# A change to a kernel

A Trainium2 kernel in raw Bass. Each change is traced through the code before it is run; then its result is given, and at the end why.

## The inputs

From the reference program:

~~~python
kernel_name = 'mk_metaformer_d4_conv_nchw256_r4_406051'
~~~

The reference program's inputs, by name, type and shape:

~~~text
x: float32 [8, 64, 16, 16]
L0_conv_Wq: float32 [64, 64]
L0_conv_bq: float32 [64]
L0_conv_Wk: float32 [64, 64]
L0_conv_bk: float32 [64]
L0_conv_Wv: float32 [128, 64]
L0_conv_bv: float32 [128]
L0_conv_Wf: float32 [64, 64]
L0_conv_bf: float32 [64]
L0_conv_bn_gamma: float32 [64]
L0_conv_bn_beta: float32 [64]
L0_conv_bn_mean: float32 [64]
L0_conv_bn_var: float32 [64]
L0_ffn_router_w: float32 [8, 64]
L0_ffn_w1: float32 [8, 64, 64]
L0_ffn_b1: float32 [8, 64]
L0_ffn_w2: float32 [8, 64, 64]
L0_ffn_b2: float32 [8, 64]
L1_conv_qkv_w: float32 [192, 64]
L1_conv_qkv_b: float32 [192]
L1_conv_fc_w: float32 [4, 4]
L1_conv_fc_b: float32 [4]
L1_conv_ln_g: float32 [16]
L1_conv_ln_b: float32 [16]
L1_conv_proj_w: float32 [64, 64]
L1_conv_proj_b: float32 [64]
L1_ffn_gate_w: float32 [64, 16]
L1_ffn_gate_b: float32 [16]
L1_ffn_w1: float32 [16, 64, 128]
L1_ffn_w2: float32 [16, 64, 128]
L1_ffn_w3: float32 [16, 128, 64]
L2_conv_phi_w: float32 [24, 256]
L2_conv_phi_b: float32 [24]
L2_conv_rms_w: float32 [256]
L2_conv_alpha_pre: float32 [1]
L2_conv_alpha_post: float32 [1]
L2_conv_alpha_res: float32 [1]
L2_conv_conv_w: float32 [64, 64, 3, 3]
L2_conv_conv_b: float32 [64]
L2_ffn_router_w: float32 [8, 64]
L2_ffn_w1: float32 [8, 64, 64]
L2_ffn_b1: float32 [8, 64]
L2_ffn_w2: float32 [8, 64, 64]
L2_ffn_b2: float32 [8, 64]
L3_conv_codebook: float32 [256, 64]
L3_ffn_gate_w: float32 [64, 8]
L3_ffn_gate_b: float32 [8]
L3_ffn_W1: float32 [8, 64, 128]
L3_ffn_b1: float32 [8, 128]
L3_ffn_W2: float32 [8, 128, 64]
L3_ffn_b2: float32 [8, 64]
~~~

## The kernel

This version passes the check below. Parts that the changes do not touch are left out, as marked.

~~~python
import concourse.bass as bass
from concourse import mybir
from contextlib import ExitStack
B, C, H, W = 8, 64, 16, 16
P = 128
NT = B * H * W // P
HALF = NT // 2
NPIX = H * W
DILS = (1, 2, 4, 8)
PADX = 8
CODES = 256
EPS_C, EPS_T = 1e-6, 1e-5
MOE = [dict(E=8, D2=64, act="gelu", skip=True, norm=True, swiglu=False),
       dict(E=16, D2=128, act="silu", skip=False, norm=True, swiglu=True),
       dict(E=8, D2=64, act="gelu", skip=True, norm=True, swiglu=False),
       dict(E=8, D2=128, act="gelu", skip=False, norm=False, swiglu=False)]
PACKS = {
# ... lines 18 to 21 left out
    "c1": [("xR", P, NT * C)],
    "r": [("rw0", P, 8), ("rw1", P, 16), ("rw2", P, 8), ("rw3", P, 8), ("gb1", P, 16), ("gb3", P, 8),
          ("b1_0", P, 4), ("b1_2", P, 4), ("b1_3", P, 8), ("b2_0", 16, 64), ("b2_2", 16, 64), ("b2_3", 16, 64),
          ("rank8", P, 8), ("rank16", P, 16)],
    "l1": [("qkvw", P, 192), ("qkvb", P, 192), ("shift", P, 8 * P), ("fcrep", P, 4), ("fcb", P, 64), ("fcmask", P, 64),
# ... lines 27 to 35 stand in the diff
WSCALE = 64.0
# ... lines 37 to 50 stand in the diff
    at, where = 0, {}
    for name, rows, cols in spec:
        where[name] = (at, rows, cols)
        at += cols
    return where, at
def metaformer(nc: bass.Bass, dram, codebook, out):
# ... lines 57 to 59 left out
    AX = mybir.AxisListType.X
    ctx = ExitStack()
    with ctx:
# ... lines 63 to 66 left out
        packs, K = {}, {}
        kvx_mem = sb("kvx_mem", [P, 3 * (NT + 2 * PADX) * 2 * C])
        staged_at = NT * 256
        for pk, spec in PACKS.items():
# ... lines 71 to 79 left out
        packs["half"] = sb("pack_half", [P, width], fp16)[:, :]
        for name, (at, rows, cols) in where.items():
            K[name] = packs["half"][0:rows, at:at + cols]
        WH, WL = {}, {}
# ... lines 84 to 87 left out
        res = sb("res", [P, NT, C])
        base = sb("base", [P, NT, C])
# ... lines 90 to 95 left out
        veps = sb("veps", [P, 64])
        rstd = sb("rstd", [P, 64])
# ... lines 98 to 100 left out
        big = sb("big", [P, 2 * 2304])
# ... lines 102 to 125 left out
        mix = sb("mix", [64 * 2, 64])
        projs = sb("projs", [P, 64])
# ... lines 128 to 136 left out
        phig = sb("phig", [64, 24, 4])
        phis = sb("phis", [64, 24])
# ... lines 139 to 155 left out
        o2 = sb("o2", [P, NT, 16])
        rm = [sb(f"rm{i}", [P, NT]) for i in range(6)]
        c2 = sb("c2", [P, NT, 32], fp16)
# ... lines 159 to 170 stand in the diff
        loaded = {pk: sem("loaded_" + pk) for pk in packs}
        S = {n: sem(n) for n in (
            "vec_step src_ready high_ready low_ready halves_T chan_act chan_vec weight_scaled weight_high weight_low_pool weight_low_vec "
# ... lines 174 to 180 stand in the diff
            "ce_ready post_ready bias_added conv_out conv_scaled conv_added cb_sq norm_out norm_set z_squared zz_ready dot_out nd_ready max_ready idx_ready gathered0 gathered1 gathered2 gathered3 stored").split()}
        block = ctx.enter_context(nc.Block())
        chunks = 4
        SPL = ["ln0", "ln1", "ln2", "stk", "fln", "ln3", "ln4", "ln5", "ln6", "ln7"]
        TRN = [x for x in SPL if x != "ln4"]
        units = [m["E"] * m["D2"] // P for m in MOE]
        first_unit = [chunks * sum(units[:m]) for m in range(4)]
        def spreads(m):
            return chunks * sum(units[a] for a in SPREAD if a < m)
        def added_before(m):
            return chunks * sum(units[a] for a in DIRECT if a < m)
# ... lines 192 to 198 stand in the diff
        SUMMED_BY_TENSOR = 0
        SHIFTS = [(i, r) for r in (0, 2) for i in range(4)]
        slots = [big[:, 768 * n:768 * n + 768] for n in range(6)] + \
                [pool_prod[:, 768 * n:768 * n + 768] for n in range(3)]
        logit_slots = [slots[4 + n % 4] for n in range(4)] + slots[0:4] + [slots[4 + n % 4] for n in range(4)]
        def taps(r, i, a, c0, c1):
            first = kvx[:, r, PADX - DILS[i]:PADX - DILS[i] + NT, a, c0:c1]
# ... lines 206 to 209 left out
        def _(sp):
            for pk in ("x", "r", "m1", "l2", "m3"):
                sp.dma_start(packs[pk], dram[pk]).then_inc(loaded[pk], 16)
            for c in range(chunks):
                sp.wait_ge(S["out_added"], added_before(3) + units[3] * (c + 1))
                t = slice(4 * c, 4 * c + 4)
                sp.dma_start(out[:, t, :], res[:, t, :]).then_inc(S["stored"], 16)
            sp.wait_ge(S["stored"], 16 * chunks)
        @block.gpsimd
        def _(pool):
# ... lines 220 to 231 stand in the diff
                                                       ALU.subtract)
                    last.then_inc(S["weight_low_pool"], 1)
            nc.gpsimd.memset(zrow[:, :], 0.0).then_inc(S["consts_set"], 1)
            nc.gpsimd.memset(probe[:, :], 0.0).then_inc(S["consts_set"], 1)
            nc.gpsimd.memset(minus[:, :], -WSCALE / 2).then_inc(S["consts_set"], 1)
            scale_weights(["wqkv"])
# ... lines 238 to 246 stand in the diff
            def unit_lows(m):
# ... lines 248 to 254 stand in the diff
                pool.wait_ge(S["routed"], 1)
# ... lines 256 to 266 stand in the diff
                    .then_inc(S["pads_set"], 1)
            unit_lows(1)
            nc.gpsimd.tensor_tensor(cb2, K["cbT"], K["cbT"], ALU.mult).then_inc(S["cb_sq"], 1)
            pool.wait_ge(S["post_ready"], 1)
            nc.gpsimd.tensor_tensor(base[:, :, :], res[:, :, :],
                                    cbs[:, :].unsqueeze(1).broadcast_to([P, NT, C]), ALU.add)\
                .then_inc(S["bias_added"], 1)
            pool.wait_ge(S["bias_added"], 1)
# ... lines 275 to 281 stand in the diff
                    out=zq[:, x, :], out_offset=None, in_=codebook,
                    in_offset=bass.IndirectOffsetOnAxis(ap=ix8[:, x, 0:1], axis=0))\
                    .then_inc(S[f"gathered{x // 4}"], 16)
# ... lines 285 to 291 stand in the diff
                nc.scalar.activation(xt[:, 4 * c:4 * c + 4, 0, :], src[:, 4 * c:4 * c + 4, :], ACT.Copy)\
                    .then_inc(S["high_ready"], 1)
            def split(name, between=None):
                src = {"stk": stk, "fln": fx}.get(name, xn)
                for c in range(2 if name in AFTER_MOE else 0, chunks):
                    high(name, c, src)
                if between:
                    between()
                if name in TRN:
# ... lines 301 to 306 stand in the diff
            def moe(m):
                cfg = MOE[m]
                E = cfg["E"]
                for h in range(2):
                    act.wait_ge(S["sub_ready"], 2 * m + h + 1)
                    t = slice(HALF * h, HALF * h + HALF)
                    nc.scalar.activation(rp[:, t, 0:E], rl[:, t, 0:E], ACT.Exp).then_inc(S["exp_ready"], 1)
                load_table(ACT.Silu if cfg["swiglu"] else ACT.Gelu)
                if m in SPREAD:
                    act.wait_ge(S["comb_T"], 2 * SPREAD.index(m) + 1)
                    nc.scalar.activation(cT[0:2 * E, 0:1024], bank[4][0:2 * E, :].bitcast(fp16), ACT.Copy)\
                        .then_inc(S["comb_act"], 1)
                N = chunks * units[m]
                if m == 3:
                    for k in range(N):
                        n = first_unit[m] + k
                        act.wait_ge(S["h_out"], n + 1)
                        if n >= DEPTH:
                            act.wait_ge(S["second_out"], n - DEPTH + 1)
                        for dst, done in ((g, "act_out"), (gh, "unit_high")):
                            nc.scalar.activation(dst[:, n % DEPTH, :], bank[k % 4][:, :], ACT.Gelu,
# ... lines 328 to 333 stand in the diff
                        high(f"ln{2 * m + 2}", 0)
                        high(f"ln{2 * m + 2}", 1)
                    if k < N:
# ... lines 337 to 360 stand in the diff
                nc.scalar.activation(big[:, 256 * n:256 * n + 256].rearrange("p (t c) -> p t c", c=P),
                                     qkv[:, 2 * n:2 * n + 2, 0:P], ACT.Square).then_inc(S["sq_ready"], 1)
            weight_high("wqkv")
# ... lines 364 to 377 left out
            for j in range(4):
                nc.scalar.activation(eg[:, j, :], bank[2 + j // 2][:, 256 * (j % 2):256 * (j % 2) + 256], ACT.Exp,
                                     bias=small[:, 4 + j:5 + j], scale=1.0 / 128,
# ... lines 381 to 387 stand in the diff
            split("ln2")
            for n, (i, r) in enumerate(SHIFTS):
                act.wait_ge(S["shift_out"], n + 1)
                for kv in range(2):
                    nc.scalar.activation(kvx[:, r, PADX:PADX + NT, kv, 16 * i:16 * i + 16],
                                         bank[4 + n % 4][:, :].rearrange("p (x a c) -> p x a c", a=2, c=16)[:, :, kv, :],
                                         ACT.Copy).then_inc(S["shift_in"], 1)
# ... lines 395 to 408 left out
            for x in range(NT):
                if x == 8:
                    act.wait_ge(S["cz_ready"], 1)
                    nc.scalar.activation(hx[:, 8:24], co[:, 8:24], ACT.Exp).then_inc(S["ce_ready"], 1)
                    nc.scalar.activation(hx[:, 0:8], co[:, 0:8], ACT.Exp, scale=-1.0).then_inc(S["ce_ready"], 1)
                act.wait_ge(S["stack_T"], x + 1)
                nc.scalar.activation(stack[:, :, x, :], bank[2 + x % 4][:, 0:3 * P].rearrange("p (r t) -> p r t", r=3),
                                     ACT.Copy).then_inc(S["stack_act"], 1)
            act.wait_ge(S["post_ready"], 1)
            for h in range(2):
                act.wait_ge(S["conv_out"], h + 1)
                nc.scalar.activation(fx[:, 8 * h:8 * h + 8, :], bank[h][:, :].rearrange("p (x c) -> p x c", c=C),
                                     ACT.Copy, scale=sc[:, 5:6]).then_inc(S["conv_scaled"], 1)
# ... lines 422 to 438 left out
        def _(dve):
            V = nc.vector
            steps = [0]
            def seq(ins):
                steps[0] += 1
                ins.then_inc(S["vec_step"], 1)
                dve.wait_ge(S["vec_step"], steps[0])
            def bc(ap, n):
                return ap.unsqueeze(len(ap.shape)).broadcast_to(list(ap.shape) + [n])
            def row(ap, n):
                return ap.unsqueeze(1).broadcast_to([ap.shape[0], n] + list(ap.shape[1:]))
            def rsqrt(dst, src, n):
                bits = seed[:, 0:n]
                seq(V.tensor_scalar(bits, src.bitcast(i32), 1, None, ALU.arith_shift_right))
                seq(V.tensor_scalar(dst.bitcast(i32), bits, -1.0, float(0x5F1FFFF9), ALU.mult, ALU.add))
                tmp, part = bits.bitcast(fp32), step_part[:, 0:n]
                seq(V.scalar_tensor_tensor(tmp, dst, -0.703952253, dst, ALU.mult, ALU.mult))
                seq(V.tensor_tensor(tmp, tmp, src, ALU.mult))
                seq(V.scalar_tensor_tensor(dst, tmp, 1.68191391, dst, ALU.add, ALU.mult))
                V.scalar_tensor_tensor(tmp, dst, -1.0, dst, ALU.mult, ALU.mult)
                seq(V.tensor_scalar_mul(part, dst, 3.0 / 8))
                seq(V.tensor_tensor(tmp, tmp, src, ALU.mult))
                seq(V.scalar_tensor_tensor(tmp, tmp, 10.0 / 3, tmp, ALU.add, ALU.mult))
                seq(V.scalar_tensor_tensor(dst, tmp, 5.0, part, ALU.add, ALU.mult))
            def low(name, c, src=xn):
                t = slice(4 * c, 4 * c + 4)
                dve.wait_ge(S["high_ready"], chunks * SPL.index(name) + c + 1)
                V.tensor_tensor(xt[:, t, 1, :], src[:, t, :], xt[:, t, 0, :], ALU.subtract)\
                    .then_inc(S["low_ready"], 1)
# ... lines 468 to 488 left out
            def normed(src, x0, x1):
                seq(V.tensor_tensor(xn[:, x0:x1, :], src[:, x0:x1, :], bc(mean[:, x0:x1], C), ALU.subtract))
                for x in range(x0, x1, 4):
                    V.tensor_tensor(xn[:, x:x + 4, :], xn[:, x:x + 4, :], bc(rstd[:, x:x + 4], C), ALU.mult)\
                        .then_inc(S["src_ready"], 1)
# ... lines 494 to 511 left out
            def routing(m):
# ... lines 513 to 567 left out
                if m in DIRECT:
                    out_scale = 1 / (WSCALE * CSCALE) if cfg["swiglu"] else 1 / WSCALE
                    for (_, Ex, _, _, _), d in zip(A, D):
                        last = V.scalar_tensor_tensor(Ex, Ex, out_scale, bc(d[2], E), ALU.mult, ALU.mult)
                        if m == 3 and d is D[1]:
                            last.then_inc(S["routed"], 1)
                            dve.wait_ge(S["routed"], 1)
# ... lines 575 to 580 left out
                for (_, Ex, _, _, _), t in zip(A, halves):
                    alternate(V.tensor_scalar_mul(c2[:, t, 0:E], Ex, CSCALE))
                for h, ((_, Ex, _, _, _), t) in enumerate(zip(A, halves)):
                    dve.wait_ge(S["vec_step"], steps[0] - 1 + h)
# ... lines 585 to 592 stand in the diff
            def moe(m):
                cfg = MOE[m]
                routing(m)
                U = units[m]
                N = chunks * U
                if cfg["swiglu"]:
                    gated_units(m)
                    return
# ... lines 601 to 638 stand in the diff
                c, e = j // U, j % U
                dve.wait_ge(S["second_out"], first_unit[m] + j + 1)
                if j >= 1:
                    dve.wait_ge(S["out_added"], added_before(m) + j)
                for t in range(4):
                    x = 4 * c + t
                    last = V.scalar_tensor_tensor(res[:, x, :], bank[4 + j % 4][:, 64 * t:64 * t + 64],
                                                  rp[:, x, e:e + 1], res[:, x, :], ALU.mult, ALU.add)
                last.then_inc(S["out_added"], 1)
            def gated_units(m):
                U, N, n0 = units[m], chunks * units[m], first_unit[m]
                for k in range(N + LAG + 1):
                    if k < N:
                        dve.wait_ge(S["act_out"], n0 + k + 1)
                        V.scalar_tensor_tensor(gw[:, (n0 + k) % DEPTH, :], g[:, (n0 + k) % DEPTH, :], CSCALE / WSCALE,
                                               bank[2 + k % 2][:, :], ALU.mult, ALU.mult).then_inc(S["weighted"], 1)
# ... lines 655 to 657 left out
                    if k == LAG + 2 * U + 1:
                        dve.wait_ge(S["out_added"], added_before(m) + 2 * U + 2)
# ... lines 660 to 663 left out
                    if k == N + LAG:
                        low(f"ln{2 * m + 2}", 0)
                        low(f"ln{2 * m + 2}", 1)
                dve.wait_ge(S["out_added"], added_before(m) + N)
            def plain_units(m):
                N, n0 = chunks * units[m], first_unit[m]
# ... lines 670 to 680 stand in the diff
                for name in names:
                    dve.wait_ge(S["weight_high"], HIGHS.index(name) + 1)
                    V.scalar_tensor_tensor(WL[name], K[name], WSCALE, WH[name], ALU.mult, ALU.subtract)\
                        .then_inc(S["weight_low_vec"], 1)
            dve.wait_ge(loaded["c0"], 16)
            for n in range(8):
                dve.wait_ge(S["qkv_out"], n + 1)
                V.scalar_tensor_tensor(qkv[:, 2 * n:2 * n + 2, :],
                                       bank[n % 4][:, :].rearrange("p (t c) -> p t c", c=256), 1 / WSCALE,
                                       row(K["bqkv"], 2), ALU.mult, ALU.add).then_inc(S["qkv_in"], 1)
                if n in (4, 6, 7):
                    n0, n1 = {4: (0, 3), 6: (3, 6), 7: (6, 8)}[n]
                    dve.wait_ge(S["sq_ready"], n1)
                    last = V.tensor_reduce(veps[:, 4 * n0:4 * n1],
# ... lines 695 to 722 left out
            seq(V.tensor_reduce(gsum[:, :], kvc[:, :, 8:16], AX, ALU.add))
            blocks = row(bc(K["blockmask"], 8), 4)
            V.tensor_tensor(bdg[:, :, :, :], bc(bc(gsum[:, :], 16), 8), blocks, ALU.mult)\
# ... lines 726 to 739 stand in the diff
                    dve.wait_ge(S["gexp_ready"], j + 2)
                    seq(V.reciprocal(small[:, 12 + j:14 + j], small[:, 8 + j:10 + j]))
# ... lines 742 to 768 stand in the diff
                t = slice(8 * j, 8 * j + 8)
                dve.wait_ge(S["wf_out"], j + 1)
                seq(V.tensor_tensor(xn[:, t, :], bank[j][:, :].rearrange("p (t c) -> p t c", c=C),
                                    row(bfs[:, :], 8), ALU.add))
# ... lines 773 to 776 left out
            dve.wait_ge(loaded["r"], 16)
            dve.wait_ge(S["src_ready"], chunks * SPL.index("ln1") + chunks)
# ... lines 779 to 781 left out
            for n in range(8):
                t = slice(2 * n, 2 * n + 2)
                dve.wait_ge(S["kv1_out"], n + 1)
                src = bank[n % 4][:, 0:384].rearrange("p (t c) -> p t c", c=192)
# ... lines 786 to 794 left out
            for n, (r, i) in enumerate(LOGIT_ORDER):
                if r != 1:
                    dve.wait_ge(S["shift_in"], 2 * (SHIFTS.index((i, r)) + 1))
                product = logit_slots[n]
                last = V.tensor_tensor(product.rearrange("p (s x c) -> p s x c", s=3, c=16),
# ... lines 800 to 960 left out
        def _(pe):
            T = nc.tensor
            ident = K["ident"]
            def transposed(name):
                for j in range(2):
                    if name in AFTER_MOE:
                        pe.wait_ge(S["acc_in"], chunks * SPREAD.index(AFTER_MOE.index(name)) + 3 + j)
                    for x in range(8):
                        if x % 4 == 0:
                            pe.wait_ge(S["low_ready"], chunks * SPL.index(name) + 2 * j + x // 4 + 1)
                        mm = T.transpose(bank[6 + j][:, :].bitcast(fp16)[:, P * x:P * x + P],
                                         xt[:, 8 * j + x, :, :].rearrange("p a c -> p (a c)"), K["identh"])
                    mm.then_inc(S["halves_T"], 1)
            def chan_ready(name):
                pe.wait_ge(S["chan_act"], TRN.index(name) + 1)
                pe.wait_ge(S["chan_vec"], TRN.index(name) + 1)
# ... lines 977 to 985 left out
            def split_weights(name):
                if name in POOL_LOWS:
                    pe.wait_ge(S["weight_low_pool"], POOL_LOWS.index(name) + 1)
                else:
                    pe.wait_ge(S["weight_low_vec"], VEC_LOWS.index(name) + 1)
            def moe(m):
                cfg = MOE[m]
                E, U = cfg["E"], units[m]
                sel = K["sel3" if m == 3 else "sel0"]
                N = chunks * U
                n0 = first_unit[m]
                ahead = 0 if cfg["swiglu"] else 1
                early_units = 2 if cfg["swiglu"] else 4
                def first(k):
# ... lines 1000 to 1006 stand in the diff
                    names = [(f"w1_{m}", bank[k % hb])] + ([("wu_1", bank[2 + k % 2])] if cfg["swiglu"] else [])
                    for name, dst in names:
                        T.matmul(dst[:, :], WH[name][:, P * un:P * un + P], x, start=True, stop=False)
                        mm = T.matmul(dst[:, :], WL[name][:, P * un:P * un + P], x, start=False, stop=True)
                    mm.then_inc(S["h_out"], 1)
                def spread(k):
                    n, c, un = n0 + k, k // U, k % U
                    if k >= 2:
                        pe.wait_ge(S["weighted"], n - 1)
                    T.matmul(bank[4 + k % 2][:, :], sel[:, P * un:P * un + P], cT[0:2 * E, 512 * c:512 * c + 512],
# ... lines 1017 to 1038 stand in the diff
                            pe.wait_ge(S["unit_low_pool" if on_pool else "unit_low_vec"], lows(m, k, on_pool))
                        for t in range(4):
                            for b, w in ((0, WH), (1, WL)):
                                mm = T.matmul(out_bank[:, 64 * t:64 * t + 64],
# ... lines 1043 to 1053 stand in the diff
                for k in range(early_units):
                    first(k)
                keep_warm(12)
                if m in SPREAD:
                    for j in range(2):
                        pe.wait_ge(S["comb_ready"], 2 * SPREAD.index(m) + j + 1)
                        for x in range(8):
                            mm = T.transpose(bank[4 + j][0:2 * E, :].bitcast(fp16)[:, P * x:P * x + P],
                                             c2[:, 8 * j + x, 0:2 * E], K["identh"])
                        mm.then_inc(S["comb_T"], 1)
                    keep_warm(6)
                    pe.wait_ge(S["comb_act"], SPREAD.index(m) + 1)
                    pe.wait_ge(S["comb_vec"], SPREAD.index(m) + 1)
                    pe.wait_ge(S["b2_ready"], SPREAD.index(m) + 1)
                if m == 3:
                    pe.wait_ge(S["b2_both"], 1)
                    for k in range(N + PLAIN_LAG - 1):
                        if early_units <= k + ahead < N:
                            first(k + ahead)
# ... lines 1073 to 1083 stand in the diff
            for _ in range(16):
                T.matmul(bank[2][:, 0:3 * P], K["identh"], K["rowshift"], start=True, stop=True)
            transposed("ln0")
            chan_ready("ln0")
            split_weights("wqkv")
            for n in range(8):
                if n >= 4:
                    pe.wait_ge(S["qkv_in"], n - 3)
                for e in range(2):
                    mm = project(bank[n % 4][:, 256 * e:256 * e + 256], 2 * n + e, "wqkv")
                mm.then_inc(S["qkv_out"], 1)
            keep_warm(22, unused=5)
            for j in range(4):
                if j % 2 == 0:
                    pe.wait_ge(S["qk_normed"], j // 2 + 1)
                for e in range(2):
                    for h in range(2):
                        tt = 2 * (2 * j + e) + h
                        mm = T.matmul(bank[4][64 * h:64 * h + 64, P * j:P * j + P], qkv[:, tt, 64:128],
                                      qkv[:, tt, 128:256], start=(j == 0 and e == 0), stop=(j == 3 and e == 1),
                                      skip_group_check=True)
            mm.then_inc(S["kv_out"], 1)
            for i in range(HALF):
# ... lines 1107 to 1112 left out
                mm = T.transpose(bank[6 + i // 4][:, P * (i % 4):P * (i % 4) + P],
                                 q1[:, 2 * i:2 * i + 2, :], ident)
                if i % 4 == 3:
                    mm.then_inc(S["q_T"], 1)
            pe.wait_ge(S["q_chan"], 2)
            keep_warm(14, unused=7)
            for n, (bd, b0) in enumerate(((bdg, 2), (bdc, 0))):
                pe.wait_ge(S["heads_ready"], n + 1)
                for j in range(4):
                    mm = T.matmul(bank[b0 + j // 2][:, 256 * (j % 2):256 * (j % 2) + 256], bd[:, j, :, :].rearrange("p a c -> p (a c)"),
# ... lines 1123 to 1261 left out
    for name, src in (("bf", "bf"), ("bng", "bn_gamma"), ("bnb", "bn_beta"), ("bnm", "bn_mean"), ("bnv", "bn_var")):
# ... lines 1263 to 1288 left out
    parts["lng"] = np.tile(v["L1_conv_ln_g"], 8)[:, None]
# ... lines 1290 to 1305 left out
    for name, E, per, size in (("sel0", 8, 2, 1.0), ("sel3", 8, 1, 1.0)):
# ... lines 1307 to 1316 left out
    for pk, spec in PACKS.items():
# ... lines 1318 to 1328 left out
~~~

## The check

Each version is built for the chip and then run in the instruction-level simulator with its race detector on. The run must end, and the outputs must be finite and agree with the reference within bounds. A version can fail by a data race, a semaphore race, a deadlock, NaN or inf, wrong values, a read of memory that it has not written, or a refusal by the build. The simulator fills memory that was never written with NaN and refuses most reads of bytes that still belong to an earlier tile.

## Change 1, to the kernel above

~~~diff
--- before.py
+++ after.py
@@ -27,9 +27,10 @@
            ("lng", P, 1), ("lnb", P, P), ("projw", P, 64), ("projb", P, 64)],
     "l2": [("samebatch", P, P), ("phi", 64, 96), ("rms", 64, 4), ("phib", P, 24), ("alpha", P, 24),
            ("convw", P, 576), ("convb", P, 64), ("cbT", P, CODES), ("first64", P, 1)],
-    "m0": [("w1_0", P, 512), ("w2_0", P, 256)],
+    "w2": [("w2_0", P, 256), ("w2_2", P, 256)],
+    "m0": [("w1_0", P, 512)],
     "m1": [("w1_1", P, 2048), ("wu_1", P, 2048), ("w2_1", P, 1024)],
-    "m2": [("w1_2", P, 512), ("w2_2", P, 256)],
+    "m2": [("w1_2", P, 512)],
     "m3": [("w1_3", P, 1024), ("w2_3", P, 512)],
 }
 STAGED = ("m0", "m1", "m2", "m3")
@@ -37,14 +38,15 @@
 CSCALE = 16.0
 SPREAD = [0, 2]
 DIRECT = [1, 3]
-SPLIT = [("c0", "wqkv"), ("r", "rw0"), ("m0", "w1_0"), ("m0", "w2_0"), ("l1", "qkvw"), ("r", "rw1"), ("m1", "w1_1"),
-         ("m1", "wu_1"), ("m1", "w2_1"), ("l2", "convw"), ("r", "rw2"), ("m2", "w1_2"), ("m2", "w2_2"), ("l2", "cbT"),
+SPLIT = [("c0", "wqkv"), ("r", "rw0"), ("m0", "w1_0"), ("l1", "qkvw"), ("r", "rw1"), ("m1", "w1_1"),
+         ("m1", "wu_1"), ("m1", "w2_1"), ("l2", "convw"), ("r", "rw2"), ("m2", "w1_2"), ("l2", "cbT"),
          ("r", "rw3"), ("m3", "w1_3"), ("m3", "w2_3")]
 SPLIT_COLS = 512
 PACK_OF = {name: pk for pk, name in SPLIT}
-HIGHS = ["wqkv", "w1_1", "wu_1", "w2_1", "rw0", "w1_0", "w2_0", "qkvw", "rw1", "rw2", "w1_2", "w2_2", "rw3", "w1_3",
-         "convw", "cbT", "w2_3"]
-POOL_LOWS = ["wqkv", "w1_1", "wu_1", "convw", "cbT", "w2_3"]
+HIGHS = ["wqkv", "w1_1", "wu_1", "w2_1", "rw0", "w1_0", "qkvw", "rw1", "rw2", "w1_2", "rw3", "w1_3", "w2_3",
+         "convw", "cbT"]
+POOL_SCALED = ["wqkv", "w1_1", "wu_1"]
+POOL_LOWS = POOL_SCALED + ["convw", "cbT"]
 VEC_LOWS = [name for name in HIGHS if name not in POOL_LOWS]
 HALF_PACK = [("identh", P, P), ("rowshift", P, 3 * P), ("sel0", 16, 4 * P), ("sel3", 16, 8 * P)]
 def pack_columns(spec):
@@ -159,12 +161,13 @@
         cT = sb("cT", [32, NT * P], fp16)
         b2s = sb("b2s", [16, 2, 64], fp16)
         DEPTH = 8
-        HIGH_LAG, LOW_LAG, LAG, PLAIN_LAG = 2, 3, 5, 3
+        HIGH_LAG, LAG, PLAIN_LAG, TURNED_LAG = 2, 5, 3, 2
         ring = DEPTH * 512
         g = kvx_mem[:, 0:ring].rearrange("p (a c) -> p a c", a=DEPTH)
         gw = kvx_mem[:, ring:2 * ring].rearrange("p (a c) -> p a c", a=DEPTH)
         gh = kvx_mem[:, 2 * ring:5 * ring // 2].bitcast(fp16).rearrange("p (a c) -> p a c", a=DEPTH)
         gl = kvx_mem[:, 5 * ring // 2:3 * ring].bitcast(fp16).rearrange("p (a c) -> p a c", a=DEPTH)
+        acc_out = big[:, 0:512].rearrange("p (a n) -> p a n", a=2)
         b2low = sb("b2low", [16, 65])
         b2both = sb("b2both", [16, 64], fp16)
         bank = [ctx.enter_context(nc.psum_tensor(f"bank{i}", [P, 512], fp32)) for i in range(8)]
@@ -174,7 +177,7 @@
             "consts_set qkv_out qkv_in sq_ready qk_normed q_T q_chan kv_out kv_sq "
             "norm_begun kvn_out heads_ready gate_out gmax_ready gexp_ready gated wf_in wf_out "
             "logits_out sub_ready exp_ready comb_ready comb_T comb_act comb_vec b2_ready "
-            "h_out act_out cb_out weighted out_added routed b2_both base_ready unit_high unit_low_vec unit_low_pool second_out acc_in "
+            "h_out act_out cb_out weighted out_added routed b2_both acc_copied acc_T base_ready unit_high unit_low_vec unit_low_pool second_out acc_in "
             "logit_product logit_summed value_product tap_row_summed kv1_out kv1_in shift_out shift_in att_sub att_exp mix_set mix_out pb_out pbias_in "
             "cent_ready fsq_ready proj_out "
             "pads_set stack_T stack_act xsum_ready pool_out phis_ready poolT_in co_out cz_ready "
@@ -192,7 +195,7 @@
         def low_on_pool(m, k):
             return MOE[m]["swiglu"] or k % 2 == 1
         def lows(m, k, pool):
-            before = sum(low_on_pool(a, b) == pool for a in range(m) for b in range(chunks * units[a]))
+            before = sum(low_on_pool(a, b) == pool for a in DIRECT if a < m for b in range(chunks * units[a]))
             return before + sum(low_on_pool(m, b) == pool for b in range(k + 1))
         AFTER_MOE = ("ln2", "ln4", "ln6")
         LOGIT_ORDER = [(r, i) for r in (1, 0, 2) for i in range(4)]
@@ -220,12 +223,15 @@
             def scale_weights(names):
                 for name in names:
                     pool.wait_ge(loaded[PACK_OF[name]], 16)
+                    if name not in POOL_SCALED:
+                        pool.wait_ge(S["weight_high"], HIGHS.index(name) + 1)
                     nc.gpsimd.tensor_scalar(K[name], K[name], WSCALE, 1.0, ALU.mult, ALU.mult)\
                         .then_inc(S["weight_scaled"], 1)
             def weight_lows(names):
                 for name in names:
                     pool.wait_ge(S["weight_high"], HIGHS.index(name) + 1)
                     cols = K[name].shape[1]
+                    pool.wait_ge(S["weight_scaled"], POOL_LOWS.index(name) + 1)
                     for at in range(0, cols, SPLIT_COLS):
                         part = slice(at, min(at + SPLIT_COLS, cols))
                         last = nc.gpsimd.tensor_tensor(WL[name][:, part], K[name][:, part], WH[name][:, part],
@@ -238,9 +244,6 @@
             weight_lows(["wqkv"])
             scale_weights(["w1_1", "wu_1"])
             weight_lows(["w1_1", "wu_1"])
-            scale_weights(["convw", "cbT", "w2_3"])
-            pool.wait_ge(S["gexp_ready"], 4)
-            weight_lows(["convw", "cbT", "w2_3"])
             def with_skip(m):
                 pool.wait_ge(S["src_ready"], chunks * (SPL.index(f"ln{2 * m + 1}") + 1))
                 nc.gpsimd.tensor_tensor(base[:, :, :], res[:, :, :], xn[:, :, :], ALU.add).then_inc(S["base_ready"], 1)
@@ -248,7 +251,7 @@
                 for k in range(chunks * units[m]):
                     if low_on_pool(m, k):
                         n = first_unit[m] + k
-                        pool.wait_ge(S["unit_high"], n + 1)
+                        pool.wait_ge(S["unit_high"], added_before(m) + k + 1)
                         nc.gpsimd.tensor_tensor(gl[:, n % DEPTH, :], gw[:, n % DEPTH, :], gh[:, n % DEPTH, :],
                                                 ALU.subtract).then_inc(S["unit_low_pool"], 1)
             def plain_lows():
@@ -256,11 +259,12 @@
                 for k in range(chunks * units[3]):
                     if low_on_pool(3, k):
                         n = first_unit[3] + k
-                        pool.wait_ge(S["unit_high"], n + 1)
+                        pool.wait_ge(S["unit_high"], added_before(3) + k + 1)
                         nc.gpsimd.tensor_tensor(gl[:, n % DEPTH, :], g[:, n % DEPTH, :], gh[:, n % DEPTH, :],
                                                 ALU.subtract).then_inc(S["unit_low_pool"], 1)
             with_skip(0)
-            unit_lows(0)
+            scale_weights(["convw", "cbT"])
+            weight_lows(["convw", "cbT"])
             pool.wait_ge(S["second_out"], chunks * units[0])
             for x in (0, PADX + NT):
                 nc.gpsimd.memset(kvx[:, :, x:x + PADX, :, :].rearrange("p r x a c -> p r (x a c)"), 0.0)\
@@ -275,7 +279,6 @@
             pool.wait_ge(S["conv_scaled"], 2)
             nc.gpsimd.tensor_tensor(base[:, :, :], base[:, :, :], fx[:, :, :], ALU.add).then_inc(S["conv_added"], 1)
             with_skip(2)
-            unit_lows(2)
             for x in range(NT):
                 pool.wait_ge(S["idx_ready"], x + 1)
                 nc.gpsimd.indirect_dma_start(
@@ -285,7 +288,7 @@
             plain_lows()
         @block.scalar
         def _(act):
-            for pk in ("c0", "half", "c1", "m0", "l1", "m2"):
+            for pk in ("c0", "half", "c1", "m0", "l1", "m2", "w2"):
                 act.dma_start(packs[pk], dram[pk]).then_inc(loaded[pk], 16)
             def high(name, c, src=xn):
                 act.wait_ge(S["src_ready"], chunks * SPL.index(name) + c + 1)
@@ -301,6 +304,13 @@
                     act.wait_ge(S["halves_T"], 2 * TRN.index(name) + 1)
                     nc.scalar.activation(xs[:, 0:1024], bank[6][:, :].bitcast(fp16), ACT.Copy)\
                         .then_inc(S["chan_act"], 1)
+            def copy_out(m, c):
+                done = SPREAD.index(m) * chunks + c
+                act.wait_ge(S["second_out"], first_unit[m] + units[m] * (c + 1))
+                if done >= 2:
+                    act.wait_ge(S["acc_T"], done - 1)
+                nc.scalar.activation(acc_out[:, c % 2, :], bank[6 + c % 2][:, 0:256], ACT.Copy)\
+                    .then_inc(S["acc_copied"], 1)
             def load_table(function):
                 act.wait_ge(S["consts_set"], 2)
                 nc.scalar.activation(probe[:, 1:2], probe[:, 0:1], function)
@@ -328,6 +338,21 @@
                                                  bias=K["b1_3"][:, k % units[m]:k % units[m] + 1],
                                                  scale=1 / WSCALE).then_inc(S[done], 1)
                     return
+                if m in SPREAD:
+                    for k in range(N):
+                        n = first_unit[m] + k
+                        act.wait_ge(S["h_out"], n + 1)
+                        if n >= DEPTH:
+                            act.wait_ge(S["second_out"], n - DEPTH + 1)
+                        nc.scalar.activation(g[:, n % DEPTH, :], bank[k % 4][:, :], ACT.Gelu,
+                                             bias=K[f"b1_{m}"][:, k % units[m]:k % units[m] + 1],
+                                             scale=1 / WSCALE).then_inc(S["act_out"], 1)
+                        if k >= 6 and (k - 6) % units[m] == 0:
+                            copy_out(m, (k - 6) // units[m])
+                    copy_out(m, chunks - 1)
+                    high(f"ln{2 * m + 2}", 0)
+                    high(f"ln{2 * m + 2}", 1)
+                    return
                 for k in range(N + LAG + 1):
                     n = first_unit[m] + k
                     if k == N + 3:
@@ -337,24 +362,19 @@
                         act.wait_ge(S["h_out"], n + 1)
                         if n >= DEPTH:
                             act.wait_ge(S["second_out"], n - DEPTH + 1)
-                        if cfg["swiglu"]:
-                            nc.scalar.activation(g[:, n % DEPTH, :], bank[k % 2][:, :], ACT.Silu, scale=1 / WSCALE)\
-                                .then_inc(S["act_out"], 1)
-                        else:
-                            nc.scalar.activation(g[:, n % DEPTH, :], bank[k % 4][:, :], ACT.Gelu,
-                                                 bias=K[f"b1_{m}"][:, k % units[m]:k % units[m] + 1],
-                                                 scale=1 / WSCALE).then_inc(S["act_out"], 1)
+                        nc.scalar.activation(g[:, n % DEPTH, :], bank[k % 2][:, :], ACT.Silu, scale=1 / WSCALE)\
+                            .then_inc(S["act_out"], 1)
                     if HIGH_LAG <= k < N + HIGH_LAG:
                         n -= HIGH_LAG
                         act.wait_ge(S["weighted"], n + 1)
                         nc.scalar.activation(gh[:, n % DEPTH, :], gw[:, n % DEPTH, :], ACT.Copy)\
                             .then_inc(S["unit_high"], 1)
             def weight_high(name):
-                if name in POOL_LOWS:
-                    act.wait_ge(S["weight_scaled"], POOL_LOWS.index(name) + 1)
+                if name in POOL_SCALED:
+                    act.wait_ge(S["weight_scaled"], POOL_SCALED.index(name) + 1)
                 else:
                     act.wait_ge(loaded[PACK_OF[name]], 16)
-                nc.scalar.activation(WH[name], K[name], ACT.Copy, scale=1.0 if name in POOL_LOWS else WSCALE)\
+                nc.scalar.activation(WH[name], K[name], ACT.Copy, scale=1.0 if name in POOL_SCALED else WSCALE)\
                     .then_inc(S["weight_high"], 1)
             def square(n):
                 act.wait_ge(S["qkv_in"], n + 1)
@@ -381,7 +401,7 @@
                                      accum_out=small[:, 8 + j:9 + j]).then_inc(S["gexp_ready"], 1)
             split("ln1")
             act.wait_ge(loaded["r"], 16)
-            act.wait_ge(S["weight_low_pool"], len(POOL_LOWS))
+            act.wait_ge(S["weight_low_pool"], len(POOL_SCALED))
             act.wait_ge(S["weight_low_vec"], len(VEC_LOWS))
             moe(0)
             load_table(ACT.Exp)
@@ -585,8 +605,8 @@
                     V.scalar_tensor_tensor(c2[:, t, E:2 * E], Ex, CSCALE, c2[:, t, 0:E], ALU.mult, ALU.subtract)\
                         .then_inc(S["comb_ready"], 1)
                 if f"b2_{m}" in K:
-                    seq(V.tensor_scalar_mul(b2s[:, 0, :], K[f"b2_{m}"], WSCALE))
-                    V.scalar_tensor_tensor(b2s[:, 1, :], K[f"b2_{m}"], WSCALE, b2s[:, 0, :], ALU.mult, ALU.subtract)\
+                    seq(V.tensor_copy(b2s[:, 0, :], K[f"b2_{m}"]))
+                    V.tensor_tensor(b2s[:, 1, :], K[f"b2_{m}"], b2s[:, 0, :], ALU.subtract)\
                         .then_inc(S["b2_ready"], 1)
                 dve.wait_ge(S["comb_T"], 2 * SPREAD.index(m) + 2)
                 V.tensor_copy(cT[0:2 * E, 1024:2048], bank[5][0:2 * E, :].bitcast(fp16)).then_inc(S["comb_vec"], 1)
@@ -601,38 +621,37 @@
                 if m == 3:
                     plain_units(m)
                     return
-                for k in range(N + LAG + 1):
+                turned_units(m)
+            def turned_units(m):
+                U, N = units[m], chunks * units[m]
+                def residual(c):
+                    done = SPREAD.index(m) * chunks + c
+                    dve.wait_ge(S["acc_T"], done + 1)
+                    if c == 0:
+                        dve.wait_ge(S["base_ready"], m // 2 + 1)
+                    t = slice(4 * c, 4 * c + 4)
+                    V.scalar_tensor_tensor(res[:, t, :],
+                                           bank[6 + c % 2][:, 256:512].rearrange("p (t c) -> p t c", c=C),
+                                           1 / CSCALE, base[:, t, :], ALU.mult, ALU.add).then_inc(S["acc_in"], 1)
+                for k in range(N):
                     n = first_unit[m] + k
-                    if k < N:
-                        dve.wait_ge(S["act_out"], n + 1)
-                        src = g[:, n % DEPTH, :]
-                        dve.wait_ge(S["cb_out"], spreads(m) + k + 1)
-                        V.tensor_tensor(gw[:, n % DEPTH, :], src, bank[4 + k % 2][:, :], ALU.mult)\
-                            .then_inc(S["weighted"], 1)
-                    if LOW_LAG <= k < N + LOW_LAG and not low_on_pool(m, k - LOW_LAG):
-                        n -= LOW_LAG
-                        dve.wait_ge(S["unit_high"], n + 1)
-                        V.tensor_tensor(gl[:, n % DEPTH, :], gw[:, n % DEPTH, :], gh[:, n % DEPTH, :],
-                                        ALU.subtract).then_inc(S["unit_low_vec"], 1)
-                    if k == N and m < 3:
-                        rsqrt(rstd[:, 0:8], veps[:, 0:8], 8)
-                        normed(res, 0, 8)
-                    if k == N + LAG and m < 3:
-                        low(f"ln{2 * m + 2}", 0)
-                        low(f"ln{2 * m + 2}", 1)
-                    if k == LAG + 2 * U + 1 and m < 3:
+                    dve.wait_ge(S["act_out"], n + 1)
+                    dve.wait_ge(S["cb_out"], spreads(m) + k + 1)
+                    V.tensor_tensor(gw[:, n % DEPTH, :], g[:, n % DEPTH, :], bank[4 + k % 2][:, :], ALU.mult)\
+                        .then_inc(S["weighted"], 1)
+                    if m == 0 and 3 <= k < 7:
+                        constants[k - 3]()
+                    if k in (8, 12):
+                        residual(k // 4 - 2)
+                    if k == 13:
                         dve.wait_ge(S["acc_in"], SPREAD.index(m) * chunks + 2)
                         stats(res, 0, 8, EPS_C)
-                    if k > LAG and (k - LAG) % U == 0:
-                        c = (k - LAG) // U - 1
-                        dve.wait_ge(S["second_out"], first_unit[m] + U * (c + 1))
-                        src = base if cfg["skip"] else res
-                        if cfg["skip"]:
-                            dve.wait_ge(S["base_ready"], m // 2 + 1)
-                        t = slice(4 * c, 4 * c + 4)
-                        acc = bank[6 + c % 2][:, 0:256].rearrange("p (t c) -> p t c", c=C)
-                        V.scalar_tensor_tensor(res[:, t, :], acc, 1 / (WSCALE * CSCALE), src[:, t, :],
-                                               ALU.mult, ALU.add).then_inc(S["acc_in"], 1)
+                rsqrt(rstd[:, 0:8], veps[:, 0:8], 8)
+                normed(res, 0, 8)
+                residual(2)
+                low(f"ln{2 * m + 2}", 0)
+                low(f"ln{2 * m + 2}", 1)
+                residual(3)
                 dve.wait_ge(S["acc_in"], (SPREAD.index(m) + 1) * chunks)
             def add_output(m, j):
                 U = units[m]
@@ -670,11 +689,37 @@
                 for k in range(N + PLAIN_LAG):
                     if k < N and not low_on_pool(m, k):
                         n = n0 + k
-                        dve.wait_ge(S["unit_high"], n + 1)
+                        dve.wait_ge(S["unit_high"], added_before(m) + k + 1)
                         V.tensor_tensor(gl[:, n % DEPTH, :], g[:, n % DEPTH, :], gh[:, n % DEPTH, :],
                                         ALU.subtract).then_inc(S["unit_low_vec"], 1)
                     if k >= PLAIN_LAG:
                         add_output(m, k - PLAIN_LAG)
+            def mix_weights():
+                dve.wait_ge(loaded["l1"], 16)
+                seq(V.tensor_tensor(mix[:, :].rearrange("p (t c) -> p t c", c=16),
+                                    K["fcmask"].rearrange("p (t c) -> p t c", c=16), bc(K["fcrep"], 16), ALU.mult))
+                for h in range(2):
+                    q = slice(64 * h, 64 * h + 64)
+                    last = V.tensor_tensor(mix[q, :], mix[q, :], K["ident"][q, 64 * h:64 * h + 64], ALU.add)
+                seq(last)
+            def projection_weights():
+                seq(V.tensor_scalar_mul(projs[:, :], K["projw"], K["lng"]))
+                for name, a in (("mix", mix[:, :]), ("projs", projs[:, :])):
+                    seq(V.tensor_scalar_mul(WH[name], a, WSCALE))
+                    V.scalar_tensor_tensor(WL[name], a, WSCALE, WH[name], ALU.mult, ALU.subtract)\
+                        .then_inc(S["mix_set"], 1)
+            def last_bias():
+                V.tensor_scalar_mul(b2both[:, :], K["b2_3"], WSCALE)
+                V.tensor_scalar_add(b2low[:, 64:65], K["headmask"][0:16, 0:1], -1.0)
+                seq(V.tensor_scalar_mul(b2low[:, 0:64], K["b2_3"], WSCALE))
+                V.scalar_tensor_tensor(b2both[:, :], b2both[:, :], b2low[:, 64:65], b2low[:, 0:64], ALU.mult, ALU.add)\
+                    .then_inc(S["b2_both"], 1)
+            def phi_sums():
+                dve.wait_ge(loaded["l2"], 16)
+                seq(V.tensor_tensor(phig[:, :, :], K["phi"].rearrange("p (k n) -> p k n", n=4), row(K["rms"], 24),
+                                    ALU.mult))
+                V.tensor_reduce(phis[:, :], phig[:, :, :], AX, ALU.add).then_inc(S["phis_ready"], 1)
+            constants = (mix_weights, projection_weights, last_bias, phi_sums)
             dve.wait_ge(loaded["x"], 16)
             ln(0, K["xT"].rearrange("p (t c) -> p t c", c=C), EPS_C)
             def weight_lows(names):
@@ -726,14 +771,14 @@
                 .then_inc(S["heads_ready"], 1)
             V.tensor_tensor(bdc[:, :, :, :], kvc[:, :, 0:8].unsqueeze(2).broadcast_to([P, 4, 16, 8]), blocks,
                             ALU.mult).then_inc(S["heads_ready"], 1)
-            weight_lows(VEC_LOWS[0:3])
+            weight_lows(["w2_1", "rw0", "w1_0", "qkvw", "rw1", "rw2"])
             dve.wait_ge(S["gate_out"], 1)
             for j in range(2):
                 last = V.tensor_reduce(small[:, 2 * j:2 * j + 2],
                                        bank[2 + j][:, :].rearrange("p (a c) -> p a c", c=NPIX), AX, ALU.max)
             seq(last)
             V.tensor_scalar_mul(small[:, 4:8], small[:, 0:4], -1.0 / 128).then_inc(S["gmax_ready"], 1)
-            weight_lows(VEC_LOWS[3:5])
+            weight_lows(["w1_2", "rw3"])
             dve.wait_ge(S["gate_out"], 2)
             for j in range(4):
                 if j % 2 == 0:
@@ -742,27 +787,7 @@
                 V.scalar_tensor_tensor(qkg[:, j, :], bank[j // 2][:, 256 * (j % 2):256 * (j % 2) + 256],
                                        small[:, 12 + j:13 + j], eg[:, j, :], ALU.mult, ALU.mult)\
                     .then_inc(S["gated"], 1)
-            weight_lows(VEC_LOWS[5:])
-            dve.wait_ge(loaded["l1"], 16)
-            seq(V.tensor_tensor(mix[:, :].rearrange("p (t c) -> p t c", c=16),
-                                K["fcmask"].rearrange("p (t c) -> p t c", c=16), bc(K["fcrep"], 16), ALU.mult))
-            for h in range(2):
-                q = slice(64 * h, 64 * h + 64)
-                V.tensor_tensor(mix[q, :], mix[q, :], K["ident"][q, 64 * h:64 * h + 64], ALU.add)
-            seq(V.tensor_scalar_mul(projs[:, :], K["projw"], K["lng"]))
-            for name, a in (("mix", mix[:, :]), ("projs", projs[:, :])):
-                seq(V.tensor_scalar_mul(WH[name], a, WSCALE))
-                V.scalar_tensor_tensor(WL[name], a, WSCALE, WH[name], ALU.mult, ALU.subtract)\
-                    .then_inc(S["mix_set"], 1)
-            dve.wait_ge(loaded["r"], 16)
-            V.tensor_scalar_mul(b2both[:, :], K["b2_3"], WSCALE)
-            V.tensor_scalar_add(b2low[:, 64:65], K["headmask"][0:16, 0:1], -1.0)
-            seq(V.tensor_scalar_mul(b2low[:, 0:64], K["b2_3"], WSCALE))
-            V.scalar_tensor_tensor(b2both[:, :], b2both[:, :], b2low[:, 64:65], b2low[:, 0:64], ALU.mult, ALU.add)\
-                .then_inc(S["b2_both"], 1)
-            dve.wait_ge(loaded["l2"], 16)
-            seq(V.tensor_tensor(phig[:, :, :], K["phi"].rearrange("p (k n) -> p k n", n=4), row(K["rms"], 24), ALU.mult))
-            V.tensor_reduce(phis[:, :], phig[:, :, :], AX, ALU.add).then_inc(S["phis_ready"], 1)
+            weight_lows(["w1_3", "w2_3"])
             dve.wait_ge(loaded["c1"], 16)
             xR = K["xR"].rearrange("p (t c) -> p t c", c=C)
             for j in range(2):
@@ -1000,7 +1025,10 @@
                     n, c, un = n0 + k, k // U, k % U
                     hb = 2 if cfg["swiglu"] else 4
                     if k >= hb:
-                        pe.wait_ge(S["unit_high" if m == 3 else "act_out"], n - hb + 1)
+                        if m == 3:
+                            pe.wait_ge(S["unit_high"], added_before(3) + k - hb + 1)
+                        else:
+                            pe.wait_ge(S["act_out"], n - hb + 1)
                     if cfg["swiglu"] and k >= 2:
                         pe.wait_ge(S["weighted"], n - 1)
                     x = xs[:, 512 * c:512 * c + 512]
@@ -1017,22 +1045,14 @@
                              start=True, stop=True).then_inc(S["cb_out"], 1)
                 def second(k):
                     n, c, un = n0 + k, k // U, k % U
-                    out_bank = bank[4 + k % 4 if m in DIRECT else 6 + c % 2]
-                    if m in DIRECT and k >= 4:
+                    out_bank = bank[4 + k % 4]
+                    if k >= 4:
                         pe.wait_ge(S["out_added"], added_before(m) + k - 3)
                     if m == 3:
                         T.matmul(out_bank[:, 0:256], sel[:, P * un:P * un + P],
                                  b2both[:, :].unsqueeze(1).broadcast_to([16, 4, 64]),
                                  start=True, stop=False, skip_group_check=True)
-                    if un == 0 and m in SPREAD:
-                        if SPREAD.index(m) * chunks + c >= 2:
-                            pe.wait_ge(S["acc_in"], SPREAD.index(m) * chunks + c - 1)
-                        for t in range(4):
-                            for b in range(2):
-                                T.matmul(out_bank[:, 64 * t:64 * t + 64],
-                                         cT[0:2 * E, 512 * c + P * t:512 * c + P * t + P], b2s[:, b, :],
-                                         start=(t == 0 and b == 0), stop=False, skip_group_check=True)
-                    pe.wait_ge(S["unit_high"], n + 1)
+                    pe.wait_ge(S["unit_high"], added_before(m) + k + 1)
                     for part, a in ((gh, 0), (gl, 1)):
                         if a == 1:
                             on_pool = low_on_pool(m, k)
@@ -1043,11 +1063,43 @@
                                               part[:, n % DEPTH, P * t:P * t + P],
                                               w[f"w2_{m}"][:, 64 * un:64 * un + 64],
                                               start=(cfg["swiglu"] and t == 0 and a == 0 and b == 0),
-                                              stop=(a == 1 and (m in DIRECT or un == U - 1)),
+                                              stop=(a == 1),
                                               skip_group_check=True)
                     mm.then_inc(S["second_out"], 1)
+                def tile_pairs(ap):
+                    return ap.rearrange("p (u h k) -> p h u k", h=2, k=P)
+                def turned_second(k):
+                    n, c, un = n0 + k, k // U, k % U
+                    acc = bank[6 + c % 2]
+                    if un == 0:
+                        if SPREAD.index(m) * chunks + c >= 2:
+                            pe.wait_ge(S["acc_copied"], SPREAD.index(m) * chunks + c - 1)
+                        for b in range(2):
+                            for h in range(2):
+                                T.matmul(acc[64 * h:64 * h + 64, 0:256], b2s[:, b, :],
+                                         tile_pairs(cT[0:2 * E, 512 * c:512 * c + 512])[:, h],
+                                         start=(b == 0), stop=False, skip_group_check=True)
+                    pe.wait_ge(S["weighted"], n + 1)
+                    for h in range(2):
+                        mm = T.matmul(acc[64 * h:64 * h + 64, 0:256], K[f"w2_{m}"][:, 64 * un:64 * un + 64],
+                                      tile_pairs(gw[:, n % DEPTH, :])[:, h], start=False, stop=(un == U - 1),
+                                      skip_group_check=True)
+                    mm.then_inc(S["second_out"], 1)
+                def turn_back(c):
+                    done = SPREAD.index(m) * chunks + c
+                    pe.wait_ge(S["acc_copied"], done + 1)
+                    if done >= 2:
+                        pe.wait_ge(S["acc_in"], done - 1)
+                    for u in range(2):
+                        mm = T.transpose(bank[6 + c % 2][:, 256 + P * u:256 + P * u + P],
+                                         acc_out[:, c % 2, P * u:P * u + P], ident)
+                    mm.then_inc(S["acc_T"], 1)
                 chan_ready(f"ln{2 * m + 1}")
-                split_weights(f"w2_{m}")
+                if m in DIRECT:
+                    split_weights(f"w2_{m}")
+                else:
+                    split_weights(f"w1_{m}")
+                    pe.wait_ge(loaded["w2"], 16)
                 for x in range(NT):
                     mm = project(bank[5][:, E * x:E * x + E], x, f"rw{m}")
                 mm.then_inc(S["logits_out"], 1)
@@ -1073,11 +1125,22 @@
                         if k >= PLAIN_LAG - 1:
                             second(k - PLAIN_LAG + 1)
                     return
+                if m in SPREAD:
+                    for k in range(N + TURNED_LAG):
+                        if early_units <= k + ahead < N:
+                            first(k + ahead)
+                        if k < N:
+                            spread(k)
+                        j = k - TURNED_LAG
+                        if j >= 0:
+                            turned_second(j)
+                            if j > U and j % U == 1:
+                                turn_back(j // U - 1)
+                    turn_back(chunks - 1)
+                    return
                 for k in range(N + LAG):
                     if early_units <= k + ahead < N:
                         first(k + ahead)
-                    if k < N and m in SPREAD:
-                        spread(k)
                     if k >= LAG:
                         second(k - LAG)
             pe.wait_ge(loaded["half"], 16)
~~~

### Trace

1. Hunks in order.
   - Packs: `w2_0` and `w2_2` move to a new unstaged pack `w2`.
   - `SPLIT`, `HIGHS`, `POOL_SCALED`, `POOL_LOWS`: `w2_0` and `w2_2` are no longer split, `w2_3` goes to the vector lows, and `convw`, `cbT` are scaled late.
   - Constants: `LOW_LAG` goes, `TURNED_LAG = 2` comes, and `acc_out` is a view of `big[:, 0:512]`.
   - Semaphores `acc_copied`, `acc_T`; `lows` counts only `DIRECT`.
   - Pool: waits on `weight_high` and `weight_scaled`, late scaling, `unit_lows(0)` and `unit_lows(2)` removed, `unit_high` counts rebased.
   - Scalar: loads `w2`; `copy_out`; a `SPREAD` branch without `unit_high`; `weight_high` uses `POOL_SCALED`.
   - Vector: unscaled `b2s`, `turned_units`, constants moved into the unit loop, explicit `weight_lows` lists.
   - Tensor: `turned_second`, `turn_back`, accumulators in banks 6 and 7, columns 0:256, with transposes in columns 256:512.

2. Weight counts. `VEC_LOWS` is `HIGHS` without the five pool names: w2_1, rw0, w1_0, qkvw, rw1, rw2, w1_2, rw3, w1_3, w2_3. The vector calls give 6 + 2 + 2 in that order, which closes the index waits. For `convw` the pool waits `weight_high` 14, scales in place (fourth `weight_scaled`), then waits `weight_scaled` 4 before the subtraction. The Scalar copy uses `WSCALE` on the unscaled value, since `convw` is not in `POOL_SCALED`. The order of the `weight_high` calls is left out.

3. Does the unstaging expose the ring over `kvx_mem`? The Scalar engine waits `weight_low_pool` 3 and `weight_low_vec` 10 before `moe(0)`. `convw` and `cbT` are in `l2`, which is not in `STAGED`, so the shorter pool count is enough. The PE reads `K["w2_0"]` after `pe.wait_ge(loaded["w2"], 16)`, and `act.dma_start` covers that pack.

4. `unit_high` numbering. Only modules 1 and 3 increment it. `units` = 4, 16, 4, 8; `added_before(1)` = 0 and `added_before(3)` = 64. Module 1 raises it 1..64 and module 3 65..96. Every printed wait uses `added_before(m) + k + 1`, so the counts agree.

5. Arithmetic of the turned form. `tile_pairs` splits 512 tokens as (u h k); `acc[64h + c, 128u + k]` holds tile 2u+h. The transpose puts it at column 256 + 128u + 64h + c, that is 64·(2u+h)+c, which matches `"p (t c) -> p t c"`. `w2` and `b2s` are unscaled and cT carries `CSCALE`, so `1 / CSCALE` is right. `start=(b == 0)` for each h clears quadrants 0-1 or 2-3 only, so the two h groups do not clear each other.

6. Can a transpose clear an open accumulation in its own bank? `turn_back` runs when j > 4 and j % 4 == 1: j=5 writes bank 6 while chunk 1 is in bank 7; j=9 writes bank 7 while chunk 2 is in bank 6; j=13 writes bank 6 while chunk 3 is in bank 7. The last call comes after all units. The alternation closes this.

7. Deadlock in module 0. Vector k=8 needs `acc_T` 1, from PE k=7 (j=5). That needs `acc_copied` 1, from Scalar k=6, which needs `second_out` 4, from PE k=5. Vector k=12 needs `acc_T` 2, from PE k=11, which needs Scalar k=10 and `second_out` 8 from PE k=9. PE k=11 also waits `weighted` 10, raised before Vector k=12. At the tail, `turn_back(2)` needs `acc_in` 1 and `turn_back(3)` needs 2; both are already given. `high` for ln2 comes after `copy_out(3)`, which needs `second_out` 16 and `acc_T` 2. No cycle appears.

8. Reuse of `acc_out`. Chunk 2 overwrites half 0 after `acc_T` 1, so the transposes of chunk 0 have read it. Whether `stats` uses `big` as scratch is in left-out lines.

9. Who still reads bank 6 when chunk 2 opens it? Readers of chunk 0 in bank 6 are two: `copy_out(0)` on columns 0:256 and `residual(0)` on columns 256:512. The opening write is in `turned_second(8)`: `pe.wait_ge(S["acc_copied"], SPREAD.index(m) * chunks + c - 1)`, which is `acc_copied` 1. That covers the Scalar read alone. The removed block waited `acc_in` here.

10. Is `residual(0)` ordered some other way? Vector k=8 issues the multiply with `.then_inc(S["weighted"], 1)`, making 9, and only then `residual(0)`, which reads `bank[6][:, 256:512]` and increments `acc_in`. PE at k=10 runs `first(11)` (waits `act_out` 8), `spread(10)` (`weighted` n-1 = 9), then `turned_second(8)`. Its bias matmuls write `acc[0:64, 0:256]` and `acc[64:128, 0:256]` of bank 6 before `pe.wait_ge(S["weighted"], n + 1)`, also 9. Nothing on PE up to there waits `acc_in` 1 or `weighted` 10. The first PE wait that implies the read has ended is `spread(11)` at `weighted` 10, one trip later.

11. Do different columns save it? The Trainium skill's PSUM page says a collision is by bank and 32-partition quadrant, that disjoint columns of a bank still collide for a TensorE write against a VectorE read, and that the reader mostly gets wrong data. Here all four quadrants are shared. By timing too, the read starts just after `weighted` 9, and PE reaches bank 6 after one 512-column matmul from the same event, so overlap is likely.

12. The same gap repeats. `residual(1)` at Vector k=12 reads bank 7 after `weighted` 13, while PE k=14 passes `weighted` 13 and opens chunk 3 in bank 7 with `acc_copied` 2. Module 2 repeats both. Chunks 2 and 3 are safe: `transposed` waits `acc_in` 3 and 4 on banks 6 and 7.

13. Remaining places. Scalar `copy_out(2)` on bank 6 needs `second_out` 12, hence `weighted` past 9, issued behind `residual(0)` on the in-order Vector queue. `gw` slot reuse passes through `second_out` n - 7 and `act_out`. The moved constants wait `l1` and `l2`, and `r` is loaded per an earlier left-in wait. `seq(last)` closes `mix`.

14. Weighing. Counts, arithmetic, bits and progress hold. The one fault is the unordered pair on banks 6 and 7: a VectorE read of `residual(0)` or `residual(1)` against the next chunk's bias matmuls. It comes first in module 0, chunk 2. The bytes differ, so the values could survive in a simulator, and a detector that works by bytes alone would let it go. By the bank rule it is a conflict, and the forecast is a data race.

Verdict before the run: it fails with a data race (chance of passing: 27 in 100).

### Result

The version failed with a data race.

~~~text
PsumBankConflict: PSUM bank conflict (core 0): PE WRITE(bank6) and the earlier DVE READ(bank6) both use PSUM bank 6, partitions 0-31, and nothing orders them: the earlier instruction is DVE instruction #245 and engine PE is only synchronized with DVE instructions through #244.
Prior Instruction I-1670 : DVE TensorScalarPtr wait:S[base_ready]>=1 out=[dt.float32@res_set:[[1024, 128], [1, 256]]] in=[dt.float32@bank6_set+256:[[512, 128], [1, 256]], 0.0625, dt.float32@base_set:[[1024, 128], [1, 256]]] op0=AluOpType.mult reverse0=False op1=AluOpType.add reverse1=False apply_transpose=False is_tensor_scalar_addr=False is_scalar_tensor_tensor=True is_tensor_tensor_scan=False negate_second_output=False  update:S[acc_in]++1
Current Instruction I-4232 :  PE Matmult wait:S[acc_copied]>=1 out=[dt.float32@bank6_set:[[512, 64], [1, 256]]] in=[dt.float16@cT_set+1024:[[2048, 16], [256, 2], [1, 128]], dt.float16@b2s_set:[[128, 16], [1, 64]]] start_tensor_calc=True stop_tensor_calc=False tile_size=(32, 64) tile_position=(0, 0) 
~~~

## Trying a fix

Steps 9 and 10 found this. DVE #245 is `residual(0)` reading bank 6 from column 256; the PE Matmult, waiting only `acc_copied` 1, opens chunk 2 there, synchronized with DVE only through #244. One `acc_in` wait also mends step 12's bank 7 and module 2 repeats.

~~~diff
--- before.py
+++ after.py
@@ -1074,5 +1074,5 @@
                     if un == 0:
                         if SPREAD.index(m) * chunks + c >= 2:
-                            pe.wait_ge(S["acc_copied"], SPREAD.index(m) * chunks + c - 1)
+                            pe.wait_ge(S["acc_in"], SPREAD.index(m) * chunks + c - 1)
                         for b in range(2):
                             for h in range(2):
~~~

`acc_in` 1 and 2 end the two reads before chunks 2 and 3 open; each read follows `acc_T`, hence `acc_copied`, so the Scalar copy stays covered. Vector k=8 and k=12 need transposes from PE k=7 and k=11, before the new waits at k=10 and k=14, so no cycle forms. What remains is a hidden fault, such as `stats` scratch overlapping `acc_out` in `big`, or the unseen `weight_high` order. Passing is more likely than not. Chance of passing: 77 in 100.

The patched version passed the check.

The check passes, so the order of both reads before the next chunk's opening is confirmed; a chip was not tried. The patch cures the fault. The `acc_copied` order stays, through `acc_T`. It leaves the later `acc_in` wait in `turn_back`, same count, redundant but harmless. The forecast's doubts about `stats` scratch and the `weight_high` order rested on left-out lines; neither showed as a fault.

## Why change 1 failed

The rule, in the message and in the Trainium skill's PSUM page, is that a conflict goes by bank and 32-partition quadrant, not by column. Before the change, the `acc_in` wait at the chunk's opening protected the bank.

A chip would be harmed if the two overlap: the page states that a TensorE write against a VectorE read raises `PSUM_COLLISION` and that colliding reads mostly return wrong data.

The trace in hindsight. The forecast was right. Steps 9 and 10 decided it, and step 11 gave the rule.

Step 4 is worded too widely. It says that every printed `unit_high` wait uses `added_before(m) + k + 1`, but `first` in module 3 waits `added_before(3) + k - hb + 1`. The base is the same, so the counts still agree. Recounted and holding: `acc_in` 1 and 2 for `turn_back(2)` and `turn_back(3)` in module 0, `unit_high` 1..64 and 65..96, and the Vector order 6 + 2 + 2.

The doubt in step 14, whether a detector by bytes would let the pair pass, is settled: this one goes by bank. The repeats in step 12 are not named by the message; the patched version covers them with the same wait. Steps 2 and 8 left the `weight_high` order and the scratch of `stats` to unprinted lines, and the pass of the patched version shows no fault from either.

To carry over. When a PSUM bank gains a second region with its own reader, check that the waits before the bank's next write cover every other engine still reading any column of that bank in the 32-partition quadrants being written, not only the reader of the columns being overwritten.
